# A change to a kernel

A Trainium2 kernel in Tile for eight cores. Each change is traced through the code before it is run; then its result is given, and at the end why.

## The inputs

From the reference program:

~~~python
kernel_name = 'mk_vit_tower_d1_tok_img768_r4_28b017'
~~~

The reference program's inputs, by name, type and shape, before any split over the cores:

~~~text
x: bfloat16 [64, 3, 224, 224]
L0_tok_W: bfloat16 [192, 768]
L0_tok_b: bfloat16 [192]
L0_tok_class_token: bfloat16 [1, 192]
L0_tok_pos_embed: bfloat16 [197, 192]
L0_attn_w_q: bfloat16 [8, 192, 96]
L0_attn_w_k: bfloat16 [8, 192, 96]
L0_attn_w_v: bfloat16 [8, 192, 96]
L0_attn_w_o: bfloat16 [8, 96, 192]
L0_attn_rel_emb: bfloat16 [8, 199, 96, 1]
L0_ffn_qkv_w: bfloat16 [192, 2304]
L0_ffn_qkv_b: bfloat16 [2304]
L0_ffn_q_norm_w: bfloat16 [64]
L0_ffn_q_norm_b: bfloat16 [64]
L0_ffn_k_norm_w: bfloat16 [64]
L0_ffn_k_norm_b: bfloat16 [64]
L0_ffn_wg_w: bfloat16 [192, 10]
L0_ffn_wg0_w: bfloat16 [192, 2]
L0_ffn_wg1_w: bfloat16 [192, 2]
L0_ffn_proj_w: bfloat16 [768, 192]
L0_ffn_proj_b: bfloat16 [192]
~~~

## The kernel

This version passes the check below. Lines that stand in the diff are not repeated here, as marked.

~~~python
import concourse.bass as bass
import concourse.tile as tile
from concourse import mybir
from concourse.masks import make_identity
BF = mybir.dt.bfloat16
F32 = mybir.dt.float32
ACT = mybir.ActivationFunctionType
ALU = mybir.AluOpType
AX = mybir.AxisListType.X
# ... lines 10 to 16 stand in the diff
T0 = (0, 98)
KROWS = (98, 99)
D = 192
H1, D1 = 8, 96
H2, D2 = 12, 64
PW = 2 * SEQ
XW = SEQ * 16
LN_EPS = 1e-5
GATE_EPS = 1.1920928955078125e-07
def input_shard_spec():
    return {"x": (("core_a", "core_b", "hbm"), None, None, None)}
def kernel(tc, ins, outs):
    nc = tc.nc
    out = outs[0]
# ... lines 31 to 38 stand in the diff
class Kern:
# ... lines 40 to 62 stand in the diff
        for n in range(NXS):
            self.X.append(cp.tile([96, XW], BF, name=f"x{n}"))
        self.load_x(0)
        self.ident = cp.tile([128, 128], BF, name="ident")
        make_identity(nc, self.ident[:])
        for n in range(NXS):
            nc.gpsimd.memset(self.X[n][:, 0:8], 0.0)
        pos = cp.tile([T, 2, D], BF, name="pos")
        brow = cp.tile([T, 2, D], BF, name="brow")
        for t in range(2):
            nc.scalar.dma_start(out=pos[:, t, :], in_=ins["L0_tok_pos_embed"][T0[t]:T0[t] + T, :])
            nc.scalar.dma_start(out=brow[:, t, :], in_=ins["L0_tok_b"][None, :].to_broadcast([T, D]))
        nc.scalar.dma_start(out=brow[0:1, 0, :], in_=ins["L0_tok_class_token"][:, :])
        self.tab = cp.tile([T, 2, D], F32, name="tab")
        nc.vector.tensor_add(self.tab[:], pos[:], brow[:])
        self.load_x(1)
        self.rel = self.wp.tile([100, 2, H1, D1], BF, name="rel", tag="P1", bufs=3)
        nc.scalar.dma_start(out=self.rel[:, 0], in_=ins["L0_attn_rel_emb"][:, 0:100, :, 0].rearrange("h j d -> j h d"))
        nc.scalar.dma_start(out=self.rel[0:99, 1], in_=ins["L0_attn_rel_emb"][:, 100:199, :, 0].rearrange("h j d -> j h d"))
        self.w1 = {}
        for k in "qkv":
            a = cp.tile([96, H1, D1], BF, name=f"w{k}0")
            b = cp.tile([96, H1, D1], BF, name=f"w{k}1")
            src = ins[f"L0_attn_w_{k}"]
            nc.sync.dma_start(out=a[:], in_=src[:, 0:96, :].rearrange("h e d -> e h d"))
            nc.sync.dma_start(out=b[:], in_=src[:, 96:192, :].rearrange("h e d -> e h d"))
            self.w1[k] = (a, b)
        self.wo = cp.tile([128, 6, D], BF, name="wo")
        nc.sync.dma_start(out=self.wo[:], in_=ins["L0_attn_w_o"][:, :, :].rearrange("h d e -> (h d) e").rearrange("(c p) e -> p c e", p=128))
        self.load_x(2)
        self.load_x(3)
        W2a = cp.tile([96, 2304], BF, name="w2a")
        W2b = cp.tile([97, 2304], BF, name="w2b")
        nc.sync.dma_start(out=W2a[:], in_=ins["L0_ffn_qkv_w"][0:96, :])
        nc.sync.dma_start(out=W2b[0:96, :], in_=ins["L0_ffn_qkv_w"][96:192, :])
        nc.sync.dma_start(out=W2b[96:97, :], in_=ins["L0_ffn_qkv_b"][None, :])
        ga = cp.tile([96, 14], BF, name="ga")
        gb = cp.tile([97, 14], BF, name="gb")
        nc.gpsimd.memset(gb[:], 0.0)
        for nm, c0, c1 in (("wg1", 0, 2), ("wg0", 2, 4), ("wg", 4, 14)):
            nc.sync.dma_start(out=ga[:, c0:c1], in_=ins[f"L0_ffn_{nm}_w"][0:96, :])
            nc.sync.dma_start(out=gb[0:96, c0:c1], in_=ins[f"L0_ffn_{nm}_w"][96:192, :])
        self.ga, self.gb = ga, gb
        self.W2a, self.W2b = W2a, W2b
        self.wp_ = cp.tile([128, 6, D], BF, name="wproj")
        nc.sync.dma_start(out=self.wp_[:], in_=ins["L0_ffn_proj_w"][:, :].rearrange("(c p) e -> p c e", p=128))
        self.pb = cp.tile([T, D], BF, name="pb")
        nc.sync.dma_start(out=self.pb[:], in_=ins["L0_ffn_proj_b"][None, :].to_broadcast([T, D]))
        nw = cp.tile([128, 3], BF, name="nw")
        for i in range(2):
            for c, nm in enumerate(("q_norm_w", "k_norm_w", "q_norm_b")):
                nc.sync.dma_start(out=nw[64 * i:64 * i + 64, c:c + 1], in_=ins[f"L0_ffn_{nm}"][:, None])
        self.wt = cp.tile([96, 8, D], BF, name="wt")
        wq0 = self.wp.tile([128, 8, 96], BF, name="wq0p", tag="sq")
        wq1 = self.wp.tile([64, 8, 96], BF, name="wq1p", tag="sq")
        nc.scalar.activation(wq0[:].rearrange("p ix (half k) -> p ix half k", half=2), wn0[:].rearrange("p (k half ix) -> p ix half k", half=2, ix=8), ACT.Copy)
        nc.vector.tensor_copy(wq1[:].rearrange("p ix (half k) -> p ix half k", half=2), wn1[:].rearrange("p (k half ix) -> p ix half k", half=2, ix=8))
        for g in range(2):
            ps = self.M(BF)
            for i in range(4):
                ix = 4 * g + i
                for (w, lo, hi) in ((wq0, 0, 128), (wq1, 128, 192)):
                    src = w[:, ix, :]
                    nc.tensor.transpose(ps[0:96, i * D + lo:i * D + hi], src, self.ident[0:hi - lo, 0:hi - lo])
            nc.vector.tensor_copy(self.wt[:, 4 * g:4 * g + 4, :], ps[0:96, 0:4 * D].rearrange("p (i e) -> p i e", e=D))
        self.eps = cp.tile([128, 1], F32, name="eps")
# ... lines 129 to 144 stand in the diff
        eng = nc.sync
        for half in range(2):
            st = 16 - 8 * half
            for c in range(3):
                p0 = 48 * half + 16 * c
                eng.dma_start(
                    out=self.X[n % NXS][p0:p0 + 16, st:st + 14 * 224].rearrange("p (y w) -> p y w", w=224),
                    in_=x[n, c].rearrange("(y i) w -> i y w", i=16))
    def setup_bias(self):
        nc, cp = self.nc, self.cp
        es = cp.tile([100, 2, H1], F32, name="es")
        nc.vector.reduce_sum(es[:, 0], self.rel[:, 0], axis=AX)
        nc.vector.reduce_sum(es[0:99, 1], self.rel[0:99, 1], axis=AX)
        idf = cp.tile([100, 100], F32, name="idf")
        make_identity(nc, idf[:])
        ps = self.M()
        nc.tensor.transpose(ps[0:8, 0:100], es[:, 0], idf[:])
        nc.tensor.transpose(ps[0:8, 100:199], es[0:99, 1], idf[0:99, 0:99])
        eb = cp.tile([8, 199], F32, name="eb")
        nc.scalar.activation(eb[:], ps[0:8, 0:199], ACT.Exp)
        rr = cp.tile([8, 394], BF, name="rr")
        nc.vector.tensor_copy(rr[:, 0:97], eb[:, 198:199].to_broadcast([8, 97]))
        nc.vector.tensor_copy(rr[:, 97:296], eb[:, ::-1])
        nc.vector.tensor_copy(rr[:, 296:394], eb[:, 0:1].to_broadcast([8, 98]))
        d1 = nc.dram_tensor("toep_vec", [8, 394], BF)
        d2 = nc.dram_tensor("toep_mat", [8, SEQ, SEQ], BF)
        nc.scalar.dma_start(out=d1[:, :], in_=rr[:])
        nc.scalar.dma_start(out=d2[:, :, :], in_=bass.AP(tensor=d1[:, :].tensor, offset=196, ap=[[394, 8], [-1, SEQ], [1, SEQ]]))
        self.E = cp.tile([T, H1, 2, SEQ], BF, name="E")
        for t in range(2):
            nc.scalar.dma_start(out=self.E[:, :, t, :], in_=d2[:, T0[t]:T0[t] + T, :].rearrange("h k q -> k h q"))
    def setup2(self):
        nc, cp = self.nc, self.cp
        for w, r in ((self.W2a, 96), (self.W2b, 97)):
            v = w[:, 0:1536].rearrange("p (h d) -> p h d", d=64)
            mu = cp.tile([r, 24], F32, name=f"mu{r}")
            nc.vector.reduce_sum(mu[:], v, axis=AX)
            nc.vector.tensor_scalar_mul(mu[:], mu[:], 1.0 / 64)
            nc.vector.tensor_tensor(v, v, mu[:].unsqueeze(2).to_broadcast([r, 24, 64]), ALU.subtract)
        self.Av = cp.tile([128, 1], F32, name="Av")
        self.Bv = cp.tile([128, 1], F32, name="Bv")
        kw = cp.tile([128, 1], F32, name="kw")
        nc.vector.tensor_scalar_mul(kw[:], self.nw[:, 1:2], 0.125)
        nc.vector.tensor_mul(self.Av[:], self.nw[:, 0:1], kw[:])
        nc.vector.tensor_mul(self.Bv[:], self.nw[:, 2:3], kw[:])
        self.selss = cp.tile([128, 3, 32], BF, name="selss")
        nc.gpsimd.memset(self.selss[:], 0.0)
        for s in range(3):
            for i in range(2):
                nc.gpsimd.memset(self.selss[64 * i:64 * i + 64, s, 2 * s + i:2 * s + i + 1], 1.0 / 64)
        i4 = cp.tile([128, 6], BF, name="i4")
        for g in range(4):
# ... lines 197 to 206 stand in the diff
        for t in range(2):
# ... lines 208 to 259 stand in the diff
        ctxT = wp.tile([128, 6, SEQ], BF, name="ctxT")
        for g in range(2):
            ps = self.M(BF)
            for c in range(3):
                for t in range(2):
# ... lines 265 to 462 stand in the diff
        with tc.collective(replica_groups=[list(range(8))], shared_outs=[rv], sems=1) as cc:
            cc.remote_dma_broadcast_einops(rv, ob[:].rearrange("p t e -> p (t e)"), remote_sem=cc.sems[0], repeat="R p f -> S p R f")
            cc.wait_inc(cc.sems[0], 16, acquire=[rv])
        o = self.out.rearrange("(r n) s e -> n s r e", n=NIMG)[n]
# ... lines 467 to 481 stand in the diff
~~~

## The check

Each version is built for the chip and then run in the instruction-level simulator with its race detector on. The run must end, and the outputs must be finite and agree with the reference within bounds. A version can fail by a data race, a semaphore race, a deadlock, NaN or inf, wrong values, a read of memory that it has not written, or a refusal by the build. The simulator fills memory that was never written with NaN and refuses most reads of bytes that still belong to an earlier tile. Tile gives a tile its slot at its first write; tiles of one tag take their slots in the order in which the code first writes them, while other ready work may be reordered; a deadlock over slots is found when the kernel is built.

## Change 1, to the kernel above

~~~diff
--- before.py
+++ after.py
@@ -10,7 +10,8 @@
 NIMG = 8
 NPAIR = 4
 NXS = 4
-NVS = 3
+NV1 = 4
+NV2 = 3
 NRS = 2
 SEQ = 197
 T = 99
@@ -31,8 +32,8 @@
     PSUM = bass.MemoryType.PSUM
     with tc.tile_pool(name="const", bufs=1) as cp, \
          tc.tile_pool(name="work", bufs=2) as wp, \
-         tc.tile_pool(name="ps", bufs=3, space=PSUM) as psp, \
-         tc.tile_pool(name="pm", bufs=2, space=PSUM) as pmp:
+         tc.tile_pool(name="ps", bufs=2, space=PSUM) as psp, \
+         tc.tile_pool(name="pm", bufs=4, space=PSUM) as pmp:
         K = Kern(tc, nc, ins, out, cp, wp, psp, pmp)
         K.setup()
         K.run()
@@ -40,23 +41,27 @@
     def __init__(self, tc, nc, ins, out, cp, wp, psp, pmp):
         self.tc, self.nc, self.ins, self.out = tc, nc, ins, out
         self.cp, self.wp, self.psp, self.pmp = cp, wp, psp, pmp
-        self.flip = 0
+        self.la = 0.0
+        self.lv = 0.0
     def S(self):
         return self.psp.tile([128, 2, 512], F32, name="ps_s", tag="s")
     def M(self, dt=F32):
         if dt is F32:
             return self.pmp.tile([128, 512], F32, name="ps_m", tag="m")
         return self.pmp.tile([128, 1024], BF, name="ps_mb", tag="m")
-    def evac(self, out, in_):
-        self.flip ^= 1
-        if self.flip:
-            self.nc.scalar.activation(out, in_, ACT.Copy)
+    def act(self, out, in_, func, n, **kw):
+        self.la += 70 + 0.833 * n
+        return self.nc.scalar.activation(out, in_, func, **kw)
+    def evac(self, out, in_, n, rate=1.04):
+        if self.la + 0.833 * n <= self.lv + rate * n:
+            self.act(out, in_, ACT.Copy, n)
         else:
+            self.lv += 70 + rate * n
             self.nc.vector.tensor_copy(out, in_)
     def setup(self):
         nc, ins, cp = self.nc, self.ins, self.cp
-        wn0 = self.wp.tile([128, 768], BF, name="wn0", tag="P2")
-        wn1 = self.wp.tile([64, 768], BF, name="wn1", tag="P2")
+        wn0 = self.wp.tile([128, 768], BF, name="wn0", tag="P2", bufs=3)
+        wn1 = self.wp.tile([64, 768], BF, name="wn1", tag="P2", bufs=3)
         nc.sync.dma_start(out=wn0[:], in_=ins["L0_tok_W"][0:128, :])
         nc.scalar.dma_start(out=wn1[:], in_=ins["L0_tok_W"][128:192, :])
         self.X = []
@@ -129,16 +134,16 @@
         nc.vector.memset(self.eps[:], LN_EPS)
         self.V1 = []
         self.V2 = []
-        for n in range(NVS):
+        for n in range(NV1):
             v = cp.tile([T, 2, H1, 98], BF, name=f"v1_{n}")
             nc.gpsimd.memset(v[:, :, :, 96:97], 1.0)
             self.V1.append(v)
+        for n in range(NV2):
             v = cp.tile([T, 2, H2, 66], BF, name=f"v2_{n}")
             nc.gpsimd.memset(v[:, :, :, 64:65], 1.0)
             self.V2.append(v)
         self.nw = nw
         self.Rall = cp.tile([T, NIMG, 2, H1 + H2], F32, name="rall")
-        self.h1b = [None] * NIMG
         self.recv = [cp.tile([T, 8, 2 * D], BF, name=f"recv{n}") for n in range(NRS)]
     def load_x(self, n):
         nc, x = self.nc, self.ins["x"]
@@ -197,10 +202,11 @@
             nc.vector.tensor_copy(i4[32 * g:32 * g + 32, :], self.ident[32 * g:32 * g + 32, 32 * g:32 * g + 6])
         self.selb = cp.tile([128, 3, 2, 64], BF, name="selb")
         nc.vector.tensor_copy(self.selb[:], i4[:].rearrange("p (s i) -> p s i", i=2).unsqueeze(3).to_broadcast([128, 3, 2, 64]))
-        self.idx = cp.tile([T, 4, 10], F32, name="idx")
-        nc.gpsimd.iota(self.idx[:], pattern=[[0, 4], [-1, 10]], base=16, channel_multiplier=0, allow_small_or_imprecise_dtypes=True)
-    def ln(self, h, i, xh):
+        self.idx = cp.tile([T, 2, 10], F32, name="idx")
+        nc.gpsimd.iota(self.idx[:], pattern=[[0, 2], [-1, 10]], base=16, channel_multiplier=0, allow_small_or_imprecise_dtypes=True)
+    def ln(self, h):
         nc, wp = self.nc, self.wp
+        xh = wp.tile([T, 2, D], BF, name="xh", bufs=3)
         st = wp.tile([T, 2, 6], F32, name="st", bufs=4)
         mv = wp.tile([T, 2, 2], F32, name="mv", bufs=4)
         rs = wp.tile([T, 2, 1], F32, name="rs", bufs=4)
@@ -208,52 +214,34 @@
             nc.vector.bn_stats(st[:, t, :], h[:, t, :])
         for t in range(2):
             nc.vector.bn_aggr(mv[:, t, :], st[:, t, :])
-        nc.scalar.activation(rs[:], mv[:, :, 1:2], ACT.Ln, bias=self.eps[0:T, :])
-        nc.scalar.activation(rs[:], rs[:], ACT.Exp, scale=-0.5)
-        for t in range(2):
-            nc.vector.tensor_scalar(xh[:, i, t, :], h[:, t, :], mv[:, t, 0:1], rs[:, t, :],
+        self.act(rs[:], mv[:, :, 1:2], ACT.Ln, 100, bias=self.eps[0:T, :])
+        self.act(rs[:], rs[:], ACT.Exp, 100, scale=-0.5)
+        self.lv += 1000
+        for t in range(2):
+            nc.vector.tensor_scalar(xh[:, t, :], h[:, t, :], mv[:, t, 0:1], rs[:, t, :],
                                     op0=ALU.subtract, op1=ALU.mult)
+        return xh
     def xpose(self, xh, ones):
         nc, wp = self.nc, self.wp
-        nm = "b" if ones else "a"
-        x0 = wp.tile([96, 2, SEQ], BF, name="xt0" + nm)
-        x1 = wp.tile([97, 2, SEQ], BF, name="xt1" + nm)
+        x = wp.tile([97, 2, SEQ], BF, name="xt" + ("b" if ones else "a"), bufs=3)
         if ones:
-            nc.gpsimd.memset(x1[96:97, :, :], 1.0)
-        for lo, hi, dst in ((0, 96, x0), (96, 192, x1)):
-            ps = self.M(BF)
-            n = hi - lo
-            for i in range(2):
-                for t in range(2):
-                    r = KROWS[t]
-                    nc.tensor.transpose(ps[0:n, i * 198 + T0[t]:i * 198 + T0[t] + r], xh[0:r, i, t, lo:hi], self.ident[0:r, 0:r])
-            self.nc.vector.tensor_copy(dst[0:n], ps[0:n, 0:396].rearrange("p (i c) -> p i c", c=198)[:, :, 0:SEQ])
-        return x0, x1
-    def tokens(self, p):
-        nc, wp = self.nc, self.wp
-        hs = []
-        for i in range(2):
-            n = 2 * p + i
-            ps = self.M()
+            nc.gpsimd.memset(x[96:97, 1, :], 1.0)
+        ps = self.M(BF)
+        for k in range(2):
             for t in range(2):
-                for ix in range(8):
-                    a = T0[t] * 16 + ix
-                    nc.tensor.matmul(ps[0:T, t * D:(t + 1) * D], lhsT=self.X[n % NXS][:, a:a + 16 * (T - 1) + 1:16],
-                                     rhs=self.wt[:, ix, :], start=ix == 0, stop=ix == 7)
-            h = wp.tile([T, 2, D], F32, name="h", bufs=3)
-            nc.vector.tensor_add(h[:], ps[0:T, 0:2 * D].rearrange("p (t e) -> p t e", e=D), self.tab[:])
-            hs.append(h)
-        for i in range(2):
-            if 2 * p + i + NXS < NIMG:
-                self.load_x(2 * p + i + NXS)
-        return hs
-    def outproj(self, ctxT, w, n, add, dst):
+                r = KROWS[t]
+                nc.tensor.transpose(ps[0:96, k * 198 + T0[t]:k * 198 + T0[t] + r], xh[0:r, t, 96 * k:96 * k + 96], self.ident[0:r, 0:r])
+        self.lv += 280
+        nc.vector.tensor_copy(x[0:96], ps[0:96, 0:396].rearrange("p (i c) -> p i c", c=198)[:, :, 0:SEQ])
+        return x[0:96, 0, :], (x[0:97, 1, :] if ones else x[0:96, 1, :])
+    def outproj(self, ctxT, w, add, dst):
         nc = self.nc
         po = self.M()
         for t in range(2):
             for c in range(6):
                 nc.tensor.matmul(po[0:T, t * D:(t + 1) * D], lhsT=ctxT[:, c, T0[t]:T0[t] + T], rhs=w[:, c, :],
                                  start=c == 0, stop=c == 5)
+        self.lv += 465
         nc.vector.tensor_add(dst, po[0:T, 0:2 * D].rearrange("p (t e) -> p t e", e=D), add)
     def ctx_xpose(self, ctx):
         nc, wp = self.nc, self.wp
@@ -265,198 +253,251 @@
                     r = KROWS[t]
                     cc = (3 * g + c) * 128
                     nc.tensor.transpose(ps[:, c * 198 + T0[t]:c * 198 + T0[t] + r], ctx[0:r, t, cc:cc + 128], self.ident[0:r, 0:r])
-            self.evac(ctxT[:, 3 * g:3 * g + 3, :], ps[:, 0:594].rearrange("p (c k) -> p c k", k=198)[:, :, 0:SEQ])
+            self.evac(ctxT[:, 3 * g:3 * g + 3, :], ps[:, 0:594].rearrange("p (c k) -> p c k", k=198)[:, :, 0:SEQ], 591, 0.52)
         return ctxT
-    def attn1(self, p, hs):
+    def proj1(self, n):
         nc, wp = self.nc, self.wp
-        xh = wp.tile([T, 2, 2, D], BF, name="xh")
-        for i in range(2):
-            self.ln(hs[i], i, xh)
+        ps = self.M()
+        for t in range(2):
+            for ix in range(8):
+                a = T0[t] * 16 + ix
+                nc.tensor.matmul(ps[0:T, t * D:(t + 1) * D], lhsT=self.X[n % NXS][:, a:a + 16 * (T - 1) + 1:16],
+                                 rhs=self.wt[:, ix, :], start=ix == 0, stop=ix == 7)
+        h = wp.tile([T, 2, D], F32, name="h", bufs=5)
+        self.lv += 465
+        nc.vector.tensor_add(h[:], ps[0:T, 0:2 * D].rearrange("p (t e) -> p t e", e=D), self.tab[:])
+        self.hs[n] = h
+        xh = self.ln(h)
+        if n + NXS < NIMG:
+            self.load_x(n + NXS)
+        yield 3072
         x0, x1 = self.xpose(xh, False)
-        qk = wp.tile([D1, 2, H1, PW], BF, name="qk1", tag="qk", bufs=3)
-        for a, k in enumerate("qk"):
-            w0, w1 = self.w1[k]
-            for hp in range(4):
-                ps = self.S()
-                for j in range(2):
-                    h = 2 * hp + j
-                    nc.tensor.matmul(ps[0:D1, j, 0:PW], lhsT=w0[:, h, :], rhs=x0[:], start=True, stop=False)
-                    nc.tensor.matmul(ps[0:D1, j, 0:PW], lhsT=w1[:, h, :], rhs=x1[0:96], start=False, stop=True)
-                self.evac(qk[:, a, 2 * hp:2 * hp + 2, :], ps[0:D1, :, 0:PW])
+        yield 394
+        qk = wp.tile([D1, H1, 2, SEQ], BF, name="qk1", bufs=4)
+        self.qk1[n] = qk
+        for hp in range(4):
+            ps = self.S()
+            for j in range(2):
+                h = 2 * hp + j
+                for a, k in enumerate("qk"):
+                    w0, w1 = self.w1[k]
+                    c = slice(a * SEQ, (a + 1) * SEQ)
+                    nc.tensor.matmul(ps[0:D1, j, c], lhsT=w0[:, h, :], rhs=x0, start=True, stop=False)
+                    nc.tensor.matmul(ps[0:D1, j, c], lhsT=w1[:, h, :], rhs=x1, start=False, stop=True)
+            self.evac(qk[:, 2 * hp:2 * hp + 2].rearrange("p h a s -> p h (a s)"), ps[0:D1, :, 0:PW], 788)
+            yield 1576
         w0, w1 = self.w1["v"]
-        for i in range(2):
-            for t in range(2):
-                ps = self.S()
-                sl = slice(T0[t], T0[t] + T)
-                for g in range(2):
-                    nc.tensor.matmul(ps[0:T, g, 0:384], lhsT=x0[:, i, sl], rhs=w0[:, 4 * g:4 * g + 4, :], start=True, stop=False)
-                    nc.tensor.matmul(ps[0:T, g, 0:384], lhsT=x1[0:96, i, sl], rhs=w1[:, 4 * g:4 * g + 4, :], start=False, stop=True)
-                self.evac(self.V1[(2 * p + i) % NVS][:, t, :, 0:96].rearrange("p (g h) d -> p g h d", g=2),
-                          ps[0:T, :, 0:384].rearrange("p g (h d) -> p g h d", d=96))
-        h1 = []
-        for i in range(2):
-            n = 2 * p + i
-            V = self.V1[n % NVS]
-            ctx = wp.tile([T, 2, 768], BF, name="ctx")
+        for t in range(2):
+            ps = self.S()
+            sl = slice(T0[t], T0[t] + T)
             for g in range(2):
-                P = wp.tile([T, 4, PW], BF, name="P1", bufs=3)
-                for hp in range(2):
-                    ps = self.S()
-                    for j in range(2):
-                        h = 4 * g + 2 * hp + j
-                        for kt in range(2):
-                            c = i * SEQ + T0[kt]
-                            nc.tensor.matmul(ps[0:T, j, kt * SEQ:(kt + 1) * SEQ], lhsT=qk[:, 1, h, c:c + T],
-                                             rhs=qk[:, 0, h, i * SEQ:(i + 1) * SEQ], start=True, stop=True)
-                    pp = P[:, 2 * hp:2 * hp + 2, :]
-                    nc.scalar.activation(pp, ps[0:T, :, 0:PW], ACT.Exp, scale=float(D1) ** -0.5)
-                    nc.gpsimd.tensor_tensor(pp, pp, self.E[:, 4 * g + 2 * hp:4 * g + 2 * hp + 2].rearrange("p h t q -> p h (t q)"), ALU.mult)
-                for qt in range(2):
-                    po = self.M()
-                    for j in range(4):
-                        h = 4 * g + j
-                        for kt in range(2):
-                            r = KROWS[kt]
-                            c = kt * SEQ + T0[qt]
-                            nc.tensor.matmul(po[0:T, j * 97:(j + 1) * 97], lhsT=P[0:r, j, c:c + T], rhs=V[0:r, kt, h, 0:97],
-                                             start=kt == 0, stop=kt == 1)
-                    pv = po[0:T, 0:388].rearrange("p (h d) -> p h d", d=97)
-                    r4 = self.Rall[:, n, qt, 4 * g:4 * g + 4]
-                    nc.vector.reciprocal(r4, pv[:, :, 96])
-                    nc.vector.tensor_tensor(ctx[:, qt, g * 384:(g + 1) * 384].rearrange("p (h d) -> p h d", d=96),
-                                            pv[:, :, 0:96], r4.unsqueeze(2).to_broadcast([T, 4, 96]), ALU.mult)
-            ctxT = self.ctx_xpose(ctx)
-            h = wp.tile([T, 2, D], F32, name="h1", bufs=5)
-            self.outproj(ctxT, self.wo, n, hs[i][:], h[:])
-            h1.append(h)
-        return h1
+                nc.tensor.matmul(ps[0:T, g, 0:384], lhsT=x0[:, sl], rhs=w0[:, 4 * g:4 * g + 4, :], start=True, stop=False)
+                nc.tensor.matmul(ps[0:T, g, 0:384], lhsT=x1[:, sl], rhs=w1[:, 4 * g:4 * g + 4, :], start=False, stop=True)
+            self.evac(self.V1[n % NV1][:, t, :, 0:96].rearrange("p (g h) d -> p g h d", g=2),
+                      ps[0:T, :, 0:384].rearrange("p g (h d) -> p g h d", d=96), 768)
+            yield 1536
+    def scores1(self, n, g):
+        nc = self.nc
+        qk = self.qk1[n]
+        P = self.wp.tile([T, 4, PW], BF, name="P1", bufs=3)
+        for j in range(4):
+            h = 4 * g + j
+            ps = self.M()
+            for kt in range(2):
+                nc.tensor.matmul(ps[0:T, kt * SEQ:(kt + 1) * SEQ], lhsT=qk[:, h, 1, T0[kt]:T0[kt] + T],
+                                 rhs=qk[:, h, 0, :], start=True, stop=True)
+            self.act(P[:, j, :], ps[0:T, 0:PW], ACT.Exp, PW, scale=float(D1) ** -0.5)
+            if j % 2:
+                pp = P[:, j - 1:j + 1, :]
+                nc.gpsimd.tensor_tensor(pp, pp, self.E[:, h - 1:h + 1].rearrange("p h t q -> p h (t q)"), ALU.mult)
+            yield 394
+        self.P[1, n, g] = P
+    def values1(self, n, g):
+        nc = self.nc
+        V, P = self.V1[n % NV1], self.P.pop((1, n, g))
+        if g == 0:
+            self.ctx[1, n] = self.wp.tile([T, 2, 768], BF, name="ctx", bufs=4)
+        ctx = self.ctx[1, n]
+        for qt in range(2):
+            po = self.M()
+            for j in range(4):
+                h = 4 * g + j
+                for kt in range(2):
+                    r = KROWS[kt]
+                    c = kt * SEQ + T0[qt]
+                    nc.tensor.matmul(po[0:T, j * 97:(j + 1) * 97], lhsT=P[0:r, j, c:c + T], rhs=V[0:r, kt, h, 0:97],
+                                     start=kt == 0, stop=kt == 1)
+            pv = po[0:T, 0:388].rearrange("p (h d) -> p h d", d=97)
+            r4 = self.Rall[:, n, qt, 4 * g:4 * g + 4]
+            nc.vector.reciprocal(r4, pv[:, :, 96])
+            self.lv += 600
+            nc.vector.tensor_tensor(ctx[:, qt, g * 384:(g + 1) * 384].rearrange("p (h d) -> p h d", d=96),
+                                    pv[:, :, 0:96], r4.unsqueeze(2).to_broadcast([T, 4, 96]), ALU.mult)
+            yield 776
+    def finish1(self, n):
+        ctxT = self.ctx_xpose(self.ctx.pop((1, n)))
+        yield 1182
+        h = self.wp.tile([T, 2, D], F32, name="h1", bufs=5)
+        self.outproj(ctxT, self.wo, self.hs[n][:], h[:])
+        self.h1[n] = h
+        yield 2304
     def gates(self, G):
         nc, wp, e = self.nc, self.wp, self.nc.vector
-        m = wp.tile([T, 4, 8], F32, name="gm")
-        ex = wp.tile([T, 4, 14], F32, name="gex")
-        gt = wp.tile([T, 4, 12], F32, name="gt")
+        m = wp.tile([T, 2, 8], F32, name="gm")
+        ex = wp.tile([T, 2, 14], F32, name="gex")
+        gt = wp.tile([T, 2, 12], F32, name="gt", bufs=3)
         g22 = G[:, :, 0:4].rearrange("p n (a b) -> p n a b", b=2)
         e.reduce_max(m[:, :, 0:2], g22, axis=AX)
         e.reduce_max(m[:, :, 2:3], G[:, :, 4:14], axis=AX)
         x22 = ex[:, :, 0:4].rearrange("p n (a b) -> p n a b", b=2)
-        e.tensor_tensor(x22, g22, m[:, :, 0:2].unsqueeze(3).to_broadcast([T, 4, 2, 2]), ALU.subtract)
-        e.tensor_tensor(ex[:, :, 4:14], G[:, :, 4:14], m[:, :, 2:3].to_broadcast([T, 4, 10]), ALU.subtract)
+        nc.gpsimd.tensor_tensor(x22, g22, m[:, :, 0:2].unsqueeze(3).to_broadcast([T, 2, 2, 2]), ALU.subtract)
+        nc.gpsimd.tensor_tensor(ex[:, :, 4:14], G[:, :, 4:14], m[:, :, 2:3].to_broadcast([T, 2, 10]), ALU.subtract)
         nc.scalar.activation(ex[:], ex[:], ACT.Exp)
         e.reduce_sum(m[:, :, 3:5], x22, axis=AX)
         e.reduce_sum(m[:, :, 5:6], ex[:, :, 4:14], axis=AX)
         e.reciprocal(m[:, :, 3:6], m[:, :, 3:6])
-        e.tensor_tensor(x22, x22, m[:, :, 3:5].unsqueeze(3).to_broadcast([T, 4, 2, 2]), ALU.mult)
+        nc.gpsimd.tensor_tensor(x22, x22, m[:, :, 3:5].unsqueeze(3).to_broadcast([T, 2, 2, 2]), ALU.mult)
         pr = ex[:, :, 4:14]
-        e.tensor_tensor(pr, pr, m[:, :, 5:6].to_broadcast([T, 4, 10]), ALU.mult)
-        mk = wp.tile([T, 4, 10], F32, name="gmk")
-        mk2 = wp.tile([T, 4, 10], F32, name="gmk2")
-        p2 = wp.tile([T, 4, 10], F32, name="gp2")
+        nc.gpsimd.tensor_tensor(pr, pr, m[:, :, 5:6].to_broadcast([T, 2, 10]), ALU.mult)
+        mk = wp.tile([T, 2, 10], F32, name="gmk")
+        mk2 = wp.tile([T, 2, 10], F32, name="gmk2")
+        p2 = wp.tile([T, 2, 10], F32, name="gp2")
         for src, dst in ((pr, mk), (p2[:], mk2)):
             e.reduce_max(m[:, :, 6:7], src, axis=AX)
-            e.tensor_tensor(dst[:], src, m[:, :, 6:7].to_broadcast([T, 4, 10]), ALU.is_equal)
-            e.tensor_tensor(dst[:], dst[:], self.idx[:], ALU.mult)
+            nc.vector.tensor_tensor(dst[:], src, m[:, :, 6:7].to_broadcast([T, 2, 10]), ALU.is_equal)
+            nc.gpsimd.tensor_tensor(dst[:], dst[:], self.idx[:], ALU.mult)
             e.reduce_max(m[:, :, 6:7], dst[:], axis=AX)
-            e.tensor_tensor(dst[:], dst[:], m[:, :, 6:7].to_broadcast([T, 4, 10]), ALU.is_equal)
+            nc.vector.tensor_tensor(dst[:], dst[:], m[:, :, 6:7].to_broadcast([T, 2, 10]), ALU.is_equal)
             if dst is mk:
                 e.scalar_tensor_tensor(p2[:], mk[:], -4.0, pr, op0=ALU.mult, op1=ALU.add)
-        e.tensor_add(mk[:], mk[:], mk2[:])
-        e.tensor_mul(pr, pr, mk[:])
+        nc.gpsimd.tensor_tensor(mk[:], mk[:], mk2[:], ALU.add)
+        nc.gpsimd.tensor_tensor(pr, pr, mk[:], ALU.mult)
         e.reduce_sum(m[:, :, 7:8], pr, axis=AX)
         e.tensor_scalar_max(m[:, :, 7:8], m[:, :, 7:8], GATE_EPS)
         e.reciprocal(m[:, :, 7:8], m[:, :, 7:8])
-        e.scalar_tensor_tensor(gt[:, :, 0:2], ex[:, :, 0:2], 4.0, ex[:, :, 2:3].to_broadcast([T, 4, 2]), op0=ALU.mult, op1=ALU.mult)
+        e.scalar_tensor_tensor(gt[:, :, 0:2], ex[:, :, 0:2], 4.0, ex[:, :, 2:3].to_broadcast([T, 2, 2]), op0=ALU.mult, op1=ALU.mult)
         e.scalar_tensor_tensor(m[:, :, 7:8], m[:, :, 7:8], 4.0, ex[:, :, 3:4], op0=ALU.mult, op1=ALU.mult)
-        e.tensor_tensor(gt[:, :, 2:12], pr, m[:, :, 7:8].to_broadcast([T, 4, 10]), ALU.mult)
+        nc.gpsimd.tensor_tensor(gt[:, :, 2:12], pr, m[:, :, 7:8].to_broadcast([T, 2, 10]), ALU.mult)
         return gt
-    def attn2(self, p, h1):
+    def proj2(self, n):
         nc, wp = self.nc, self.wp
-        xh = wp.tile([T, 2, 2, D], BF, name="xh")
-        h1b = []
-        for i in range(2):
-            self.ln(h1[i], i, xh)
-            hb = wp.tile([T, 2, D], F32, name="h1b", bufs=4)
-            nc.gpsimd.tensor_tensor(hb[:], h1[i][:], self.pb[:].unsqueeze(1).to_broadcast([T, 2, D]), ALU.add)
-            h1b.append(hb)
+        h1 = self.h1[n]
+        xh = self.ln(h1)
+        hb = wp.tile([T, 2, D], F32, name="h1b", bufs=4)
+        nc.gpsimd.tensor_tensor(hb[:], h1[:], self.pb[:].unsqueeze(1).to_broadcast([T, 2, D]), ALU.add)
+        self.h1b[n] = hb
+        yield 0
         x0, x1 = self.xpose(xh, True)
-        G = wp.tile([T, 4, 14], F32, name="G")
-        for i in range(2):
-            for t in range(2):
-                ps = self.S()
-                sl = slice(T0[t], T0[t] + T)
-                for g in range(2):
-                    nc.tensor.matmul(ps[0:T, g, 0:384], lhsT=x0[:, i, sl], rhs=self.W2a[:, 1536 + 384 * g:1920 + 384 * g], start=True, stop=False)
-                    nc.tensor.matmul(ps[0:T, g, 0:384], lhsT=x1[:, i, sl], rhs=self.W2b[:, 1536 + 384 * g:1920 + 384 * g], start=False, stop=True)
-                nc.tensor.matmul(ps[0:T, 1, 384:398], lhsT=x0[:, i, sl], rhs=self.ga[:], start=True, stop=False)
-                nc.tensor.matmul(ps[0:T, 1, 384:398], lhsT=x1[:, i, sl], rhs=self.gb[:], start=False, stop=True)
-                self.evac(self.V2[(2 * p + i) % NVS][:, t, :, 0:64].rearrange("p (g h) d -> p g h d", g=2),
-                          ps[0:T, :, 0:384].rearrange("p g (h d) -> p g h d", d=64))
-                nc.vector.tensor_copy(G[:, 2 * i + t, :], ps[0:T, 1, 384:398])
-        gt = self.gates(G)
-        qk = wp.tile([128, 12, PW], BF, name="qk2", tag="qk", bufs=3)
+        yield 394
+        qk = wp.tile([128, 3, 4, SEQ], BF, name="qk2", bufs=3)
+        self.qk2[n] = qk
+        sq = wp.tile([128, 3, 4, SEQ], BF, name="sq", bufs=2)
         ss = self.M()
-        for jp in range(6):
+        for s in range(3):
             ps = self.S()
+            for g in range(4):
+                c = (4 * s + g) * 128
+                dst = ps[:, g // 2, (g % 2) * SEQ:(g % 2 + 1) * SEQ]
+                nc.tensor.matmul(dst, lhsT=self.W2a[:, c:c + 128], rhs=x0, start=True, stop=False)
+                nc.tensor.matmul(dst, lhsT=self.W2b[:, c:c + 128], rhs=x1, start=False, stop=True)
+            src = ps[:, :, 0:PW]
+            q = qk[:, s].rearrange("p (b u) t -> p b (u t)", u=2)
+            self.evac(q, src, 788)
+            if s == 1:
+                nc.gpsimd.tensor_tensor(sq[:, s], qk[:, s], qk[:, s], ALU.mult)
+            else:
+                self.act(sq[:, s].rearrange("p (b u) t -> p b (u t)", u=2), src, ACT.Square, 788)
+            yield 1576
+        G = wp.tile([T, 2, 14], F32, name="G")
+        for t in range(2):
+            ps = self.S()
+            sl = slice(T0[t], T0[t] + T)
+            for g in range(2):
+                nc.tensor.matmul(ps[0:T, g, 0:384], lhsT=x0[:, sl], rhs=self.W2a[:, 1536 + 384 * g:1920 + 384 * g], start=True, stop=False)
+                nc.tensor.matmul(ps[0:T, g, 0:384], lhsT=x1[:, sl], rhs=self.W2b[:, 1536 + 384 * g:1920 + 384 * g], start=False, stop=True)
+            nc.tensor.matmul(ps[0:T, 1, 384:398], lhsT=x0[:, sl], rhs=self.ga[:], start=True, stop=False)
+            nc.tensor.matmul(ps[0:T, 1, 384:398], lhsT=x1[:, sl], rhs=self.gb[:], start=False, stop=True)
+            self.evac(self.V2[n % NV2][:, t, :, 0:64].rearrange("p (g h) d -> p g h d", g=2),
+                      ps[0:T, :, 0:384].rearrange("p g (h d) -> p g h d", d=64), 768)
+            nc.vector.tensor_copy(G[:, t, :], ps[0:T, 1, 384:398])
+            self.lv += 80
+            yield 1564
+        for s in range(3):
+            for g in range(4):
+                nc.tensor.matmul(ss[32 * g:32 * g + 32, 0:SEQ], lhsT=self.selss[:, s, :], rhs=sq[:, s, g, :],
+                                 start=s == 0, stop=s == 2)
+        lnv = wp.tile([128, SEQ], F32, name="lnv", bufs=2)
+        rs = wp.tile([128, SEQ], BF, name="rsq", bufs=2)
+        self.act(lnv[:], ss[:, 0:SEQ], ACT.Ln, SEQ, bias=self.eps[:])
+        self.act(rs[:], lnv[:], ACT.Exp, SEQ, scale=-0.5)
+        self.gt[n] = self.gates(G)
+        self.lv += 800
+        yield 591
+        for ss_ in ((0, 1), (2,)):
+            w = len(ss_)
+            pa, pb = self.S(), self.S()
+            for s in ss_:
+                for g in range(4):
+                    c = (s % 2) * SEQ
+                    nc.tensor.matmul((pa, pb)[g // 2][:, g % 2, c:c + SEQ], lhsT=self.selb[32 * g:32 * g + 32, s].rearrange("p i d -> p (i d)"),
+                                     rhs=rs[32 * g:32 * g + 32, :], start=True, stop=True, tile_position=(32 * g, 0))
+            for half, pt in ((0, pa), (1, pb)):
+                q = qk[:, ss_[0]:ss_[0] + w, 2 * half:2 * half + 2, :].rearrange("p s b t -> p b s t")
+                self.lv += 60 + 410 * w
+                nc.vector.tensor_tensor(q, pt[:, :, 0:w * SEQ].rearrange("p b (s t) -> p b s t", t=SEQ), q, ALU.mult)
+            yield 197 * w
+        qv = qk[:].rearrange("p s g t -> p (s g) t")[:, 0:6, :]
+        self.lv += 400
+        nc.vector.tensor_scalar(qv, qv, self.Av[:], self.Bv[:], op0=ALU.mult, op1=ALU.add)
+        yield 0
+    def scores2(self, n, g):
+        nc = self.nc
+        qk = self.qk2[n][:].rearrange("p s g t -> p (s g) t")
+        P = self.wp.tile([T, 6 * PW + 32], BF, name="P2", bufs=3)
+        nc.gpsimd.memset(P[:, 6 * PW:], 0.0)
+        for hp in range(3):
+            j = 3 * g + hp
+            ps = (self.M(), self.M())
+            for kt in range(2):
+                for u in range(2):
+                    nc.tensor.matmul(ps[u][0:T, kt * SEQ:(kt + 1) * SEQ], lhsT=qk[64 * u:64 * u + 64, 6 + j, T0[kt]:T0[kt] + T],
+                                     rhs=qk[64 * u:64 * u + 64, j, :], start=True, stop=True)
             for u in range(2):
-                c = (2 * jp + u) * 128
-                nc.tensor.matmul(ps[:, u, 0:PW], lhsT=self.W2a[:, c:c + 128], rhs=x0[:], start=True, stop=False)
-                nc.tensor.matmul(ps[:, u, 0:PW], lhsT=self.W2b[:, c:c + 128], rhs=x1[:], start=False, stop=True)
-            if jp % 2 == 0:
-                sq = wp.tile([128, 4, PW], BF, name="sq")
-            nc.scalar.activation(sq[:, 2 * (jp % 2):2 * (jp % 2) + 2, :], ps[:, :, 0:PW], ACT.Square)
-            nc.vector.tensor_copy(qk[:, 2 * jp:2 * jp + 2, :], ps[:, :, 0:PW])
-            if jp % 2 == 1:
-                s = jp // 2
-                for g in range(4):
-                    nc.tensor.matmul(ss[32 * g:32 * g + 32, 0:PW], lhsT=self.selss[:, s, :], rhs=sq[:, g, :],
-                                     start=s == 0, stop=s == 2)
-        lnv = wp.tile([128, PW], F32, name="lnv")
-        rs = wp.tile([128, PW], BF, name="rsq")
-        nc.scalar.activation(lnv[:], ss[:, 0:PW], ACT.Ln, bias=self.eps[:])
-        nc.scalar.activation(rs[:], lnv[:], ACT.Exp, scale=-0.5)
-        for s in range(3):
-            pa, pb = self.S(), self.S()
-            for g in range(4):
-                nc.tensor.matmul((pa, pb)[g // 2][:, g % 2, 0:PW], lhsT=self.selb[32 * g:32 * g + 32, s].rearrange("p i d -> p (i d)"),
-                                 rhs=rs[32 * g:32 * g + 32, :], start=True, stop=True, tile_position=(32 * g, 0))
-            for half, pt in ((0, pa), (1, pb)):
-                q = qk[:, 4 * s + 2 * half:4 * s + 2 * half + 2, :]
-                nc.vector.tensor_tensor(q, pt[:, :, 0:PW], q, ALU.mult)
-        nc.vector.tensor_scalar(qk[:, 0:6, :], qk[:, 0:6, :], self.Av[:], self.Bv[:], op0=ALU.mult, op1=ALU.add)
-        for i in range(2):
-            n = 2 * p + i
-            V = self.V2[n % NVS]
-            ctx = wp.tile([T, 2, 768], BF, name="ctx")
-            for g in range(2):
-                P = wp.tile([T, 6, PW], BF, name="P2", bufs=2)
-                for hp in range(3):
-                    j = 3 * g + hp
-                    ps = self.S()
-                    for kt in range(2):
-                        for u in range(2):
-                            c = i * SEQ + T0[kt]
-                            nc.tensor.matmul(ps[0:T, u, kt * SEQ:(kt + 1) * SEQ], lhsT=qk[64 * u:64 * u + 64, 6 + j, c:c + T],
-                                             rhs=qk[64 * u:64 * u + 64, j, i * SEQ:(i + 1) * SEQ], start=True, stop=True)
-                    nc.scalar.activation(P[:, 2 * hp:2 * hp + 2, :], ps[0:T, :, 0:PW], ACT.Exp)
-                for qt in range(2):
-                    po = self.M()
-                    for j in range(6):
-                        h = 6 * g + j
-                        for kt in range(2):
-                            r = KROWS[kt]
-                            c = kt * SEQ + T0[qt]
-                            nc.tensor.matmul(po[0:T, j * 65:(j + 1) * 65], lhsT=P[0:r, j, c:c + T], rhs=V[0:r, kt, h, 0:65],
-                                             start=kt == 0, stop=kt == 1)
-                    pv = po[0:T, 0:390].rearrange("p (h d) -> p h d", d=65)
-                    r6 = self.Rall[:, n, qt, 8 + 6 * g:14 + 6 * g]
-                    nc.vector.reciprocal(r6, pv[:, :, 64])
-                    f6 = wp.tile([T, 6], F32, name="f6", bufs=4)
-                    nc.vector.tensor_mul(f6[:], r6, gt[:, 2 * i + qt, 6 * g:6 * g + 6])
-                    nc.vector.tensor_tensor(ctx[:, qt, g * 384:(g + 1) * 384].rearrange("p (h d) -> p h d", d=64),
-                                            pv[:, :, 0:64], f6[:].unsqueeze(2).to_broadcast([T, 6, 64]), ALU.mult)
-            ctxT = self.ctx_xpose(ctx)
-            ob = wp.tile([T, 2, D], BF, name="ob", bufs=3)
-            self.outproj(ctxT, self.wp_, n, h1b[i][:], ob[:])
-            self.send(n, ob)
+                c = (2 * hp + u) * PW
+                self.act(P[:, c:c + PW], ps[u][0:T, 0:PW], ACT.Exp, PW)
+            yield 394
+        self.P[2, n, g] = P
+    def values2(self, n, g):
+        nc, wp = self.nc, self.wp
+        V, P, gt = self.V2[n % NV2], self.P.pop((2, n, g)), self.gt[n]
+        if g == 0:
+            self.ctx[2, n] = wp.tile([T, 2, 768], BF, name="ctx", bufs=4)
+        ctx = self.ctx[2, n]
+        for qt in range(2):
+            po = self.M()
+            for j in range(6):
+                h = 6 * g + j
+                for kt in range(2):
+                    r = KROWS[kt]
+                    c = j * PW + kt * SEQ + T0[qt]
+                    nc.tensor.matmul(po[:, j * 65:(j + 1) * 65], lhsT=P[0:r, c:c + 128], rhs=V[0:r, kt, h, 0:65],
+                                     start=kt == 0, stop=kt == 1)
+            pv = po[0:T, 0:390].rearrange("p (h d) -> p h d", d=65)
+            r6 = self.Rall[:, n, qt, 8 + 6 * g:14 + 6 * g]
+            nc.vector.reciprocal(r6, pv[:, :, 64])
+            f6 = wp.tile([T, 6], F32, name="f6", bufs=4)
+            nc.vector.tensor_mul(f6[:], r6, gt[:, qt, 6 * g:6 * g + 6])
+            self.lv += 700
+            nc.vector.tensor_tensor(ctx[:, qt, g * 384:(g + 1) * 384].rearrange("p (h d) -> p h d", d=64),
+                                    pv[:, :, 0:64], f6[:].unsqueeze(2).to_broadcast([T, 6, 64]), ALU.mult)
+            yield 780
+    def finish2(self, n):
+        ctxT = self.ctx_xpose(self.ctx.pop((2, n)))
+        yield 1182
+        ob = self.wp.tile([T, 2, D], BF, name="ob", bufs=2)
+        self.outproj(ctxT, self.wp_, self.h1b[n][:], ob[:])
+        self.send(n, ob)
+        yield 2304
     def send(self, n, ob):
         nc, tc = self.nc, self.tc
         rv = self.recv[n % NRS][:]
@@ -467,15 +508,49 @@
         for t in range(2):
             r = KROWS[t]
             nc.sync.dma_start(out=o[T0[t]:T0[t] + r], in_=rv[0:r, :, t * D:(t + 1) * D])
+    def attention(self, items):
+        units = [(a, n, g) for a, n in items for g in range(2)]
+        sc = {1: self.scores1, 2: self.scores2}
+        va = {1: self.values1, 2: self.values2}
+        fi = {1: self.finish1, 2: self.finish2}
+        yield from sc[units[0][0]](*units[0][1:])
+        for k, (a, n, g) in enumerate(units):
+            if k + 1 < len(units):
+                b = units[k + 1]
+                yield from sc[b[0]](*b[1:])
+            yield from va[a](n, g)
+            if g == 1:
+                yield from fi[a](n)
+                yield (a, n)
     def run(self):
-        hs = [None] * NPAIR
-        h1 = [None] * NPAIR
-        hs[0] = self.tokens(0)
+        self.hs, self.h1, self.h1b, self.qk1, self.qk2, self.gt = {}, {}, {}, {}, {}, {}
+        self.P, self.ctx = {}, {}
+        slots = [("A10", "P12"), ("A11", "P13"), ("A12", "P20"), ("A13", "P14"), ("A20", "P21"), ("A14", "P15"),
+                 ("A21", "P22"), ("A15", "P16"), ("A22", "P23"), ("A16", "P17"), ("A23", "P24"), ("A17", "P25"),
+                 ("A24", "P26"), ("A25", "P27"), ("A26", ""), ("A27", "")]
+        for _ in self.proj1(0):
+            pass
         self.setup_bias()
-        h1[0] = self.attn1(0, hs[0])
-        self.setup2()
-        for p in range(NPAIR):
-            if p + 1 < NPAIR:
-                hs[p + 1] = self.tokens(p + 1)
-                h1[p + 1] = self.attn1(p + 1, hs[p + 1])
-            self.attn2(p, h1[p])
+        for _ in self.proj1(1):
+            pass
+        att = self.attention([(int(a[1]), int(a[2])) for a, _ in slots])
+        cost = {"": 1, "P1": 12900, "A1": 9750, "P2": 9900, "A2": 9000}
+        for k, (a, b) in enumerate(slots):
+            if k == 2:
+                self.setup2()
+            proj = (self.proj1 if b[1] == "1" else self.proj2)(int(b[2])) if b else iter(())
+            da = db = 0.0
+            a_live = b_live = True
+            while a_live or b_live:
+                if a_live and (not b_live or da / cost[a[:2]] <= db / cost[b[:2]]):
+                    c = next(att)
+                    if isinstance(c, tuple):
+                        a_live = False
+                    else:
+                        da += c
+                else:
+                    c = next(proj, None)
+                    if c is None:
+                        b_live = False
+                    else:
+                        db += c
~~~

### Trace

1. The diff, hunk by hunk.
 - Constants: `NVS` becomes `NV1 = 4`, `NV2 = 3`.
 - Pools: `ps` 3→2 slots of two banks, `pm` 2→4 slots of one bank.
 - `act`/`evac`: the engine is chosen by Python counters `la`, `lv`.
 - `wn0`, `wn1`: tag `P2` with `bufs=3`.
 - `V1`, `V2` lists are split; `self.h1b` leaves setup.
 - `idx`: [T,2,10]. `ln` allocates `xh` per image.
 - `xpose`: one [97,2,SEQ] tile, `bufs=3`.
 - `outproj`, `ctx_xpose`: counters and signature.
 - `attn1`/`attn2` become generators `proj1`, `scores1`, `values1`, `finish1`, `proj2`, `scores2`, `values2`, `finish2`. Tags: `qk1` (4), `qk2` (3), `ctx` (4), `h` (5), `P2` (3), `sq` (2), `gt` (3), `ob` (2).
 - `gates`: several ops move to GpSimd.
 - `run`: 16 interleaved slots.

2. PSUM space: 2×2 + 4×1 = 8 banks, exactly the 8 available. `pa, pb = self.S(), self.S()` takes both `s` slots, and no yield stands between their matmuls and reads. `ps = (self.M(), self.M())` takes two of four `m` slots. `ss = self.M()` is created early but gets a slot only at its first matmul, after the G loop, and `Ln` reads it before the next yield. No slot cycle appears.

3. Does the lookahead in `attention` read a projection not yet emitted? Slot 0 (A10) emits scores of image 1; `proj1(1)` ran before the loop. Slot 3 (A13) emits scores2(0); P20 was in slot 2. Slot 5 (A14) needs P21 from slot 4. Slot 11 (A17) needs P24 from slot 10; slot 13 (A25) needs P26 from slot 12; slot 14 needs P27 from slot 13. Inputs of `proj2`: P20 (slot 2) needs `h1[0]` from slot 0; P27 (slot 13) needs `h1[7]` from slot 11. `setup2` runs at `k == 2`, before P20. The order holds.

4. Are buffers reused too early? V1: P14 in slot 3 rewrites V1[0], whose values1(0) ended in slot 0. V2: P26 (slot 12) rewrites V2[0] of image 3, finished in slot 10; P27 (slot 13) rewrites V2[1] of image 4, finished in slot 12. `qk2` and `gt` hold images 4, 5, 6 in slot 12, three slots; image 7 takes image 4's slot, whose readers were emitted in slot 12. `h` holds at most three images, `h1` at most four, `h1b` at most three. `P1` and `P2` hold two units under lookahead. All fit.

5. `values2` takes `lhsT=P[0:r, c:c + 128]`, wider than before. Does it read bytes nobody wrote? The greatest c is 5·394 + 197 + 98 = 2265, ending at 2393; the row has 2364 + 32 = 2396 columns. Columns from 2364 are set by `nc.gpsimd.memset(P[:, 6 * PW:], 0.0)`, and the earlier spill lands in later heads, all written before `self.P[2, n, g] = P`. Output partitions 99–127 of `po` are finite, and only `po[0:T...]` is read. Closed.

6. Groups sharing a bank. In `proj1` q and k lie in columns 0–196 and 197–393 of one bank; q's group stops before k's `start=True`. By the Trainium skill's PSUM page `first_mm` clears bits and not data, so q survives. The same covers `proj2`'s two groups per bank. The `ss` groups for g = 0..3 interleave but occupy different quadrants, which that page calls independent. In the `selb` loop s=0 and s=1 write one bank from the same row tile 32g; different row tiles have different banks (pa0, pa1, pb0, pb1).

7. Indices. Chunk 4s+g of `qk` is head pair j; q is 0–5 and k is 6–11, matching `qk[..., 6 + j, ...]`. `c = (s % 2) * SEQ` gives 0, 197, 0, matching the `p b (s t)` view for w = 2 and 1. `P[:, c:c + PW]` with c = (2hp+u)·394 is head 6g+2hp+u, as V expects. In `xpose` k=1 starts at column 198, and column 197 is dropped by `0:SEQ`; row 96 of half 1 is the memset 1.0 when `ones`. Values agree.

8. Operands. GpSimd's new operands (among them `G`, `ex`, `m`, `qk`, `sq`) are all SBUF. Each VectorE multiply has one PSUM input. The final slots with `b == ""` have an empty iterator and `cost[""]` = 1, so the loop ends.

9. Does SBUF hold it? Bytes per partition. Constants before: X 25,216; ident 256; pos, brow, tab 3,072; w1 9,216; wo 2,304; W2a, W2b 9,216; ga, gb 56; wproj 2,304; pb 384; nw, eps 10; wt 3,072; V1 9,408; V2 9,504; Rall 1,280; recv 12,288; es, idf, eb, rr 2,048; E 6,304; mu and the setup2 tiles 1,336. Sum 97,274. The fourth V1 adds 3,136 and `idx` loses 80: 100,330.

10. Work pool after: P1 9,456; P2 3·4,792 = 14,376; qk1 4·6,304 = 25,216; qk2 3·4,728 = 14,184; sq 9,456; xh 2,304; xta, xtb 4,728; ctx 4·3,072 = 12,288; ctxT 4,728; h 5·1,536 = 7,680; h1 7,680; h1b 6,144; lnv 1,576; rsq 788; ob 1,536; small tiles 1,728. Sum 123,868. The total is 224,198 bytes.

11. Cross-check on the passing kernel: work pool 9,456 + 9,456 + 37,824 + 6,304 + 3,072 + 6,304 + 6,144 + 4,728 + 4,608 + 7,680 + 6,144 + 3,152 + 1,576 + 2,304 + 2,880 = 111,632, with constants 208,906. The Trainium skill's SBUF page gives about 208 KiB usable, 212,992 bytes, after the DMA-descriptor scratch. The old kernel is 4,086 bytes under it; the new one is 11,206 over. It would fit only in the full 224 KiB (229,376), that is, if the scratch were not reserved.

12. Weighing. Dataflow, slot lifetimes and PSUM groups close; the riskiest new access, the 128-column read of `P`, is closed by the memset of the 32-column tail. What stays open is space: per-tag reservation exceeds the stated usable size by about 11 KB, on every schedule, and would be met at the build. The remaining doubt is whether the scratch is reserved in this build. The forecast is a refusal for lack of SBUF.

Verdict before the run: the build refuses it (chance of passing: 42 in 100).

### Result

The version was refused by the build.

~~~text
ValueError: Not enough space for pool "work" with 121.625 kb per partition, max_allocated=0 in MemoryType.SB. There was 109.65625 kb per partition left
Pool allocated at kernel.py:40
~~~

## Trying a fix

Steps 9 to 11 found it: the message's 121.625 kb for pool "work" is step 10's sum plus padding, against 109.65625 kb left. The gap is 12,256 bytes. `qk1` (4) and `qk2` (3) now reserve separately; sharing four slots, as the old `qk` tag shared three, closes it.

~~~diff
--- before.py
+++ after.py
@@ -274,5 +274,5 @@
         x0, x1 = self.xpose(xh, False)
         yield 394
-        qk = wp.tile([D1, H1, 2, SEQ], BF, name="qk1", bufs=4)
+        qk = wp.tile([D1, H1, 2, SEQ], BF, name="qk1", tag="qk", bufs=4)
         self.qk1[n] = qk
         for hp in range(4):
@@ -390,5 +390,5 @@
         x0, x1 = self.xpose(xh, True)
         yield 394
-        qk = wp.tile([128, 3, 4, SEQ], BF, name="qk2", bufs=3)
+        qk = wp.tile([128, 3, 4, SEQ], BF, name="qk2", tag="qk", bufs=4)
         self.qk2[n] = qk
         sq = wp.tile([128, 3, 4, SEQ], BF, name="sq", bufs=2)
~~~

Dropping the three `qk2` slots frees 14,184 bytes before padding, leaving about 1.9 kb spare. The new risk is slot order. Schedule slot k reads projections k and k+1 and writes k+2, so three tiles live at once; the writer of k+2 reuses tile k-2, whose last scores were emitted earlier. Four slots suffice. A fault hidden by the early refusal, in PSUM or in the generators, remains possible, but the traced order looks sound. Chance of passing: 77 in 100.

The patched version passed the check.

The patch cures the shortage for the check: the pools fit, and no slot deadlock or hidden fault showed. The patched version was not run on a chip. It gives up the separate four `qk1` and three `qk2` slots, so later projections have less room to run ahead. By the arithmetic, one slot fewer for `qk1`, `h1` and `h1b` and two fewer for `h` would also do, untested.

## Why change 1 failed

An SBUF tag reserves its full `bufs` count at the size of its largest tile, each rounded up to 32 bytes, whatever is live. That reservation rule is Tile's; the limit comes from the message. Unpadded, the work pool grows by 12,236 bytes, from 111,632 to 123,868, and the constants by 3,056. In the work pool `ctx` adds 6,144, `P2` 4,920, `sq` 3,152, `h` 3,072 and the split of `qk` into `qk1` and `qk2` only 1,576, while smaller tiles and counts elsewhere give back 6,628. So no single tag is the cause: the sum is, and sharing the `qk` slots is one way to bring it down.

On a chip. The build refuses this version, so no program exists and nothing reaches a chip.

The trace in hindsight. Steps 9 to 11 decided it, by the right cause. Step 11's "11,206 over", which step 12 repeats as "about 11 KB", is false: the shortfall is 12,256. Step 10's "123,868" leaves out 676 bytes of padding, and step 9's "100,330" is 374 bytes below the 100,704 that the message implies under a limit of 212,992, 214 of them padding. Step 11's "4,086 bytes under it" is too large for the same reason: it too is an unpadded sum. Step 8's "Each VectorE multiply has one PSUM input" is false: `nc.vector.tensor_mul(f6[:], r6, gt[:, qt, 6 * g:6 * g + 6])` has none, and is legal all the same.

Step 12's doubt is settled: the printed const tiles, padded to 32 bytes, come to 100,544, so a limit of 212,992 would leave 112,448, within 160 bytes of what the message reports, while the full 229,376 would leave far more. Steps 2 to 7 raised no second fault, and the patched version passed the check.

To carry over. When a change adds a tag, enlarges a tile or raises `bufs`, add `bufs` times the largest tile for every tag, rounded up to 32 bytes, in all SBUF pools that are open at the same time, and compare the sum with the usable size the Trainium skill gives rather than the full 224 KiB.
